# Two pre-norm residual blocks: graph attention, then GCN with stacked LSTM

A Trainium2 kernel in raw Bass, and a series of changes to it. Each change is traced through the code, then its result is given.

The kernel normalises `x`, applies graph attention and adds the result to `xs`, then normalises again, runs two graph convolutions and an LSTM over short windows, and adds that result to `xs`. `X_GROUPS` starts its second quarter at tile 16, so `TILES` is 64 and `PAIRS` is 16. `phase_a` and `phase_b` are software pipelines over pairs; one-step LSTM windows run inside `phase_b`, and those of two to four steps then run in `ROUNDS`, with two halves (`par`) using PSUM banks 0 to 3 and 4 to 7 of `ps`. The tensor engine transposes each finished pair into the bank that `bank_out` names, the vector engine adds it to `xs`, and DMAs store it. Every engine runs its own stream, and counted semaphores order one against another.

## The inputs

The reference program's inputs, by name, type and shape:

~~~text
x: float32 [32, 256, 128]
adj: float32 [256, 256]
L0_gnn_W: float32 [128, 128]
L0_gnn_a: float32 [256, 1]
L1_gnn_Wg0: float32 [128, 128]
L1_gnn_bg0: float32 [128]
L1_gnn_Wg1: float32 [128, 128]
L1_gnn_bg1: float32 [128]
L1_gnn_Wih: float32 [4, 512, 128]
L1_gnn_Whh: float32 [4, 512, 128]
L1_gnn_bih: float32 [4, 512]
L1_gnn_bhh: float32 [4, 512]
~~~

## The kernel

This version passes the check below. Parts that the changes do not touch are left out, as marked.

~~~python
import concourse.bass as bass
from concourse import mybir
from contextlib import ExitStack
def preln_gat_gcn_lstm_kernel(
    nc: bass.Bass,
    x: bass.AP,
    adj: bass.AP,
    adj_t: bass.AP,
    w_gat: bass.AP,
    w_gat_t: bass.AP,
    a_gat: bass.AP,
    w_gcn0: bass.AP,
    b_gcn0: bass.AP,
    w_gcn1: bass.AP,
    b_gcn1: bass.AP,
    w_ih_t: bass.AP,
    w_hh_t: bass.AP,
    b_ih_t: bass.AP,
    b_hh_t: bass.AP,
    out: bass.AP,
):
    fp32 = mybir.dt.float32
    fp32r = mybir.dt.float32r
    ALU = mybir.AluOpType
    ACT = mybir.ActivationFunctionType
    B, N, D = x.shape
    P = 128
    assert D == P and N == 2 * P
    TILES = B * N // P
    PAIRS = B // 2
    NODES = B * N
    QUARTER = TILES // 4
    X_GROUPS = [(0, 4), (4, 4), (8, 8)] + [(c * QUARTER, QUARTER) for c in range(1, 4)]
    FIRST = 3
    PN = 2 * N
    EPS = 1e-5
    SLOPE = 0.2
    SLOPE_RATIO = SLOPE / (1.0 - SLOPE)
    MASKED = -1e30
    SKIPS = 4
    GCN_LOADS = 10
    GATES = 4
    I, F, G, O = range(GATES)
# ... lines 44 to 46 left out
    with ctx:
        def sb(name, shape, dt=fp32):
            return ctx.enter_context(nc.sbuf_tensor(name, shape, dt))
        def sem(name):
            return ctx.enter_context(nc.semaphore(name))
        xs = sb("xs", [P, TILES, D])
        with ExitStack() as first_skips:
            wl_of = [[first_skips.enter_context(nc.sbuf_tensor(f"wl_{part}0", [P, 2, 2, GATES * D], fp32r))]
# ... lines 55 to 62 left out
        with ExitStack() as raw:
            adj_raw = raw.enter_context(nc.sbuf_tensor("adj_raw", [P, 2, N], fp32))
            adjT_raw = raw.enter_context(nc.sbuf_tensor("adjT_raw", [P, 2, N], fp32))
# ... lines 66 to 102 left out
        with ExitStack() as early:
            def sb_early(name, shape):
                return early.enter_context(nc.sbuf_tensor(name, shape, fp32))
# ... lines 106 to 112 left out
        with ExitStack() as parts_end:
            h_lo = parts_end.enter_context(nc.sbuf_tensor("h_lo", [P, NODES], fp32r))
# ... lines 115 to 117 left out
        R_C, R_TC, R_IG, R_H = 4, 5, 6, 7
        RUN = [0, 22, 43]
        RUNS = [22, 21, 21]
        def one_row(r):
            return lw[:, 1, r, :]
        ps = ctx.enter_context(nc.psum_tensor("ps", [P, 8, 512], fp32))
# ... lines 124 to 174 left out
        one_hi = sem("one_hi")
        one_lo = sem("one_lo")
        c_gate = [sem(f"c_gate{q}") for q in range(2)]
        c_act = [sem(f"c_act{q}") for q in range(2)]
        c_h = [sem(f"c_h{q}") for q in range(2)]
        c_ig = [sem(f"c_ig{q}") for q in range(2)]
        c_fc = [sem(f"c_fc{q}") for q in range(2)]
        c_cell = [sem(f"c_cell{q}") for q in range(2)]
        c_hi = [sem(f"c_hi{q}") for q in range(2)]
        c_lo = [sem(f"c_lo{q}") for q in range(2)]
        d_T = sem("d_T")
        d_out = sem("d_out")
        stored = sem("stored")
        BESIDE = 4
        def ticks(eng, depth, unroll, body, first=0, beside=None, lag=0):
            def alive(t):
                return lambda s: 0 <= t - s < PAIRS
            lead = depth + 1 + (PAIRS - depth - 1) % unroll
            for t in range(first, lead):
                body(t, t, alive(t))
            with eng.Fori(0, (PAIRS - lead) // unroll) as it:
                for k in range(unroll):
                    body(it * unroll + (lead + k), lead + k, lambda s: True)
            for t in range(PAIRS, PAIRS + depth):
                body(t, t, alive(t))
                u = t - PAIRS - lag
                if beside and 0 <= u < BESIDE:
                    beside(u, u, alive(u))
        def after(eng, s, n, least=0):
            if not isinstance(n, int) or n > least:
                eng.wait_ge(s, n)
        ROUNDS = ([(2, 8 * i, 8 * i + 4) for i in range(B // 8)]
                  + [(3, (16 * i, u), (16 * i, u + 1)) for i in range(B // 16) for u in (0, 2)]
                  + [(4, 16 * i, 16 * i + 8) for i in range(B // 16)])
        LAST = 4
        END = len(ROUNDS) - 1
        WITHIN = PAIRS // 2
        HALVED = 4
        def bank_out(q):
            if q < WITHIN:
                k, par = divmod(q, 2)
                return 4 * par + F if k == 0 else 4 * (1 - par) + I
            return [G, F, O, I][q - WITHIN] if q < WITHIN + 4 else q - WITHIN
        def steps_of(r):
            return ROUNDS[r][0]
        def chunk_of(r, par):
            return ROUNDS[r][1 + par]
        def cols_of(r, par):
            if steps_of(r) == 3:
                return 16 * (RUNS[0] if chunk_of(r, par)[1] == 0 else RUNS[1])
            return 512
        def gates_of(p):
            return GATES * p - 1
        def parts_of(p):
            return p - 1 if p == LAST else p
# ... lines 230 to 237 left out
        def acts_before(r, k):
            return act_base[r] + (0 if k == 0 else GATES + 5 * (k - 1))
        def window_cols(buf, r, par, k):
            p, chunk = steps_of(r), chunk_of(r, par)
            if p == 2:
                v = buf[:, chunk * N:(chunk + 4) * N].rearrange("f (c s m) -> f c s m", s=2, m=P)
                return v[:, :, k, :]
            if p == 4:
                v = buf[:, chunk * N:(chunk + 8) * N].rearrange("f (c s m) -> f c s m", s=4, m=P)
                return v[:, :, k, :]
            b, u = chunk
            t = 3 * u + k
            first = (t % 4) * P + 2 * RUN[t // 4]
            length = 2 * (RUNS[0] if u == 0 else RUNS[1])
            return buf[:, b * N:(b + 16) * N].rearrange("f (c t) -> f c t", c=8)[:, :, first:first + length]
        def like_window(buf2d, r, par):
            cols = cols_of(r, par)
            w = P if steps_of(r) != 3 else cols // 8
            return buf2d[:, 0:cols].rearrange("f (c m) -> f c m", m=w)
        result_of = [result[:, i, :] for result in (result0, result1) for i in range(2)]
        def wl(part, p, m):
            return wl_of[part][(p - 1) // 2][:, (p - 1) % 2, m, :]
        block = ctx.enter_context(nc.Block())
        @block.sync
        def _(sp):
            for (lo, cnt), arrived in zip(X_GROUPS, x_in):
                sp.dma_start(xs[:, lo:lo + cnt, :], x_v[:, lo:lo + cnt, :]).then_inc(arrived, 16)
            sp.dma_start(wraw[:, 0], w_ih_t).then_inc(lstm_w_in, 16)
            sp.dma_start(wraw[:, 1], w_hh_t).then_inc(lstm_w_in, 16)
            sp.wait_ge(b_zero, 1)
            for l, b in enumerate((b_gcn0, b_gcn1)):
                for r in (0, 32, 64):
                    sp.dma_start(b_raw[r:r + 1, l, :], b.rearrange("(o f) -> o f", o=1)).then_inc(gcn_w_in, 16)
            for q in range(PAIRS - HALVED):
                sp.wait_ge(d_out, q + 1)
                sp.dma_start(out_v[:, q * 4:q * 4 + 4, :], xs[:, q * 4:q * 4 + 4, :]).then_inc(stored, 16)
            for q in range(PAIRS - HALVED, PAIRS):
                sp.wait_ge(d_out, q + 1)
                sp.dma_start(out_v[:, q * 4:q * 4 + 2, :], xs[:, q * 4:q * 4 + 2, :]).then_inc(stored, 16)
            sp.wait_ge(stored, 16 * (PAIRS + HALVED))
        @block.gpsimd
        def _(pool):
            n = 0
            def done(ins):
                nonlocal n
                n += 1
                ins.then_inc(pool_step, 1)
                pool.wait_ge(pool_step, n)
            done(nc.gpsimd.memset(ident[:, :], 0.0))
            nc.gpsimd.affine_select(out=ident[:, :], in_=ident[:, :], compare_op=ALU.not_equal, fill=1.0, base=0,
                                    pattern=[[-1, P]], channel_multiplier=1).then_inc(ident_ok, 1)
            done(nc.gpsimd.memset(b_raw[:, :, :], 0.0))
# ... lines 290 to 293 left out
            done(nc.gpsimd.memset(half[:, :], -0.5))
            def norm_scale(which, lo, cnt):
                st = stats[:, which, lo:lo + cnt, :]
                me, qe, mo, qo = st[:, :, 1], st[:, :, 2], st[:, :, 4], st[:, :, 5]
# ... lines 298 to 307 left out
                done(nc.gpsimd.tensor_tensor(sc, a, half[:, 0:cnt], ALU.pow))
                nc.gpsimd.tensor_tensor(sh, c, sc, ALU.mult).then_inc(ln_ok, cnt // 4)
                pool.wait_ge(ln_ok, which * PAIRS + (lo + cnt) // 4)
            for c, (lo, cnt) in enumerate(X_GROUPS):
                pool.wait_ge(stats_ok, lo + cnt)
                norm_scale(0, lo, cnt)
                if c == FIRST:
# ... lines 315 to 351 left out
            def split_weights(p, m):
                i, j = (p - 1) // 2, (p - 1) % 2
                for c in range(2):
                    g = slice(c * 2 * D, (c + 1) * 2 * D)
                    done(nc.gpsimd.tensor_copy(wl_of[0][i][:, j, m, g], wraw[:, m, p - 1, g]))
                    ins = nc.gpsimd.tensor_tensor(wl_of[1][i][:, j, m, g], wraw[:, m, p - 1, g],
                                                  wl_of[0][i][:, j, m, g].bitcast(fp32), ALU.subtract)
                ins.then_inc(wl_ok, 1)
            pool.wait_ge(lstm_w_in, 32)
            split_weights(1, 0)
            pool.wait_ge(wl_ok, 1)
            for c in range(4):
                pool.wait_ge(stats_ok, TILES + (c + 1) * QUARTER)
                norm_scale(1, c * QUARTER, QUARTER)
            pool.wait_ge(one_lo, 1)
            for n_, (p, m) in enumerate((p, m) for p in range(2, SKIPS + 1) for m in range(2)):
                split_weights(p, m)
                pool.wait_ge(wl_ok, n_ + 2)
        @block.scalar
        def _(act):
# ... lines 372 to 381 left out
            nc.scalar.activation(warm[:, :], ident[:, 0:1], ACT.Relu)
            def normalise(which, q, which_tiles, s_v):
                for k in which_tiles:
                    i = q * 4 + k
                    ins = nc.scalar.activation(v_norm[:, k, :],
                                               xs[:, bass.ds(i, 1), :].rearrange("p o f -> p (o f)"), ACT.Relu,
                                               scale=scale[:, which, bass.ds(i, 1)],
                                               bias=shift[:, which, bass.ds(i, 1)])
                ins.then_inc(s_v, 1)
            def first_norm(t, ph, live):
                if live(0):
                    if isinstance(t, int):
                        act.wait_ge(ln_ok, t + 1 if t < 7 else PAIRS)
                    after(act, a_T, t, 0)
                    normalise(0, t, range(4), a_v)
            def early_a(t, ph, live):
                if live(1):
                    act.wait_ge(a_W, t)
                    after(act, a_att, t - 4, 0)
                    nc.scalar.activation(
                        wh[:, (ph - 1) % 4, :, 0:D + 2].rearrange("p (b u) f -> p b u f", b=2),
                        psW.rearrange("p b (u f) -> p b u f", u=2), ACT.Copy).then_inc(a_wh, 1)
                if live(0):
                    act.wait_ge(a_T, t + 1)
                    after(act, a_S, t, 0)
                    nc.scalar.activation(hT[:, :], psT, ACT.Relu).then_inc(a_hT, 1)
                if live(2):
                    m = (ph - 2) % 4
                    act.wait_ge(a_bias, t - 1)
                    after(act, a_PT, t - 5, 0)
                    for k in range(4):
                        ins = nc.scalar.activation(prob[:, m, k], score[:, m, k], ACT.Exp, scale=1.0 - SLOPE,
                                                   bias=ebias[:, m, k:k + 1])
                    ins.then_inc(a_exp, 1)
            def late_a(t, ph, live):
                if live(3):
                    act.wait_ge(a_PT, t - 2)
                    after(act, a_att, t - 3, 0)
                    nc.scalar.activation(pT[:, :, :].rearrange("p k i -> p (k i)"),
                                         psPT.rearrange("p b n -> p (b n)"), ACT.Copy).then_inc(a_pT, 1)
            def phase_a(t, ph, live):
                behind = (t - 1, ph - 1, lambda s: live(s + 1))
                early_a(*behind)
                first_norm(t, ph, live)
                late_a(*behind)
                if isinstance(t, int) and t == 4:
                    act.wait_ge(rs_ps, 1)
                    nc.scalar.activation(rs_raw[:, :], ps[:, 7, 0:N], ACT.Copy).then_inc(rs_read, 1)
            act.wait_ge(ones_ok, 1)
            def phase_b(t, ph, live):
                if live(6):
                    act.wait_ge(one_cell, t - 5)
                    nc.scalar.activation(one_row(R_TC), one_row(R_C), ACT.Tanh).then_inc(one_act, 1)
                if live(5):
                    for j, g in enumerate((I, G, O)):
                        act.wait_ge(one_gate, t * 3 + (j + 1 - 15))
                        if g == O:
                            after(act, one_h, t - 5, 0)
                        nc.scalar.activation(one_row(g), ps[:, 4 + g, :], ACT.Tanh if g == G else ACT.Sigmoid,
                                             bias=bl[:, g:g + 1]).then_inc(one_act, 1)
                for s in (4, 3, 2, 1):
                    if not live(s):
                        continue
                    act.wait_ge(b_mm[s], t - s + 1)
                    if s == 4:
                        dst = h_hi[:, bass.ds((t - 4) * PN, PN)]
                    else:
                        dst = s_hi[:, s, :]
                        after(act, b_mm[s + 1], t - s, 0)
                    nc.scalar.activation(dst, ps[:, s - 1, :], ACT.Copy if s in (1, 3) else ACT.Relu).then_inc(b_hi[s], 1)
                if live(0):
                    after(act, b_lo[0], t, 0)
                    if isinstance(t, int) and t == 0:
                        act.wait_ge(a_T, PAIRS)
                    act.wait_ge(ln_ok, t + (PAIRS + 1))
                    normalise(1, t, range(4), b_v)
            ticks(act, 5, 4, phase_a, beside=phase_b, lag=1)
            ticks(act, 6, 1, phase_b, first=BESIDE)
            act.wait_ge(wl_ok, 2 * SKIPS - 1)
            def cell_tanh(r, k, par):
                cols = cols_of(r, par)
                act.wait_ge(c_cell[par], h_base[r] + k + 1)
                nc.scalar.activation(lw[:, par, R_TC, 0:cols], lw[:, par, R_C, 0:cols], ACT.Tanh
                                     ).then_inc(c_act[par], 1)
            def gate(r, k, par, g):
                p, cols = steps_of(r), cols_of(r, par)
                j = ([I, G, O] if k == 0 else [I, G, F, O]).index(g)
                before = 0 if k == 0 else 3 + 4 * (k - 1)
                act.wait_ge(c_gate[par], gate_base[r] + before + j + 1)
                if k == 0 and g == O and r > 0:
                    act.wait_ge(c_h[par], h_base[r])
                nc.scalar.activation(lw[:, par, g, 0:cols], ps[:, 4 * par + g, 0:cols],
                                     ACT.Tanh if g == G else ACT.Sigmoid,
                                     bias=bl[:, (p - 1) * GATES + g:(p - 1) * GATES + g + 1]
                                     ).then_inc(c_act[par], 1)
            for r in range(len(ROUNDS)):
                p = steps_of(r)
# ... lines 479 to 483 left out
                else:
                    act.wait_ge(one_h, PAIRS)
                for g in (I, G, O):
                    gate(r, 0, 1, g)
                cell_tanh(r, 0, 1)
                for k in range(1, p):
                    for par in range(2):
                        for g in (I, G, F, O):
                            gate(r, k, par, g)
                        if (k, par) != (p - 1, 1):
                            cell_tanh(r, k, par)
            cell_tanh(len(ROUNDS) - 1, LAST - 1, 1)
            for q in range(PAIRS - HALVED, PAIRS):
                act.wait_ge(d_out, q + 1)
                act.dma_start(out_v[:, q * 4 + 2:q * 4 + 4, :], xs[:, q * 4 + 2:q * 4 + 4, :]).then_inc(stored, 16)
        @block.vector
        def _(dve):
            def first_statistics(c, part=0):
                dve.wait_ge(x_in[c], 16)
                for k in range(min(8, X_GROUPS[c][1])):
                    i = X_GROUPS[c][0] + part * 8 + k
                    nc.vector.bn_stats(stats[:, 0, i, :], xs[:, i, :]).then_inc(stats_ok, 1)
            first_statistics(0)
            first_statistics(1)
            dve.wait_ge(wa_ps, 1)
            nc.vector.tensor_scalar(wext[:, D + 1:D + 2], ps[:, 0, 0:1], -1.0, None, ALU.mult)
            nc.vector.tensor_scalar(wext[:, 0:1], ps[:, 0, 0:1], 1.0 - SLOPE, None, ALU.mult)
            nc.vector.tensor_copy(wa2[:, :], ps[:, 0, 1:2].to_broadcast([P, P])).then_inc(wa_ok, 1)
            first_statistics(2)
            dve.wait_ge(adj_in, 16)
            nc.vector.tensor_scalar(adj_neg[:, :, :], adj_raw[:, :, :], 0.0, MASKED, ALU.is_equal, ALU.mult
                                    ).then_inc(adj_neg_ok, 1)
            first_statistics(FIRST, 0)
            first_statistics(FIRST, 1)
            def phase_a(t, ph, live):
                def statistics(k):
                    if live(5):
                        if k == 0:
                            dve.wait_ge(a_x1, (t - 5) * 2 + 2)
                        i = (t - 5) * 4 + k
                        nc.vector.bn_stats(stats[:, 1, bass.ds(i, 1), :].rearrange("p o s -> p (o s)"),
# ... lines 525 to 528 left out
                def scores(k):
                    b, u, m = k // 2, k % 2, (ph - 1) % 4
                    return nc.vector.tensor_tensor_reduce(
                        out=score[:, m, k], in0=psS[:, b * N:(b + 1) * N], in1=adj_neg[:, u, :],
                        scale=SLOPE_RATIO, scalar=-3e38, op0=ALU.add, op1=ALU.max, accum_out=m2[:, m, k:k + 1])
                def row_maximum(k):
# ... lines 535 to 538 left out
                    elif k == 1:
                        dve.wait_ge(low_ok, t - 1)
                        nc.vector.scalar_tensor_tensor(ebias[:, m, :], m2[:, m, :], -1.0 / SLOPE_RATIO, low[:, :],
                                                       ALU.mult, ALU.min).then_inc(a_bias, 1)
                if isinstance(t, int) and t == 1:
                    dve.wait_ge(adj_neg_ok, 1)
                if live(1):
                    dve.wait_ge(a_S, t)
                for k in range(4):
                    if live(2):
# ... lines 549 to 555 left out
                if live(1):
                    dve.wait_ge(a_wh, t)
                    dve.wait_ge(a_t, t)
                    for k in range(4):
                        m, b = (ph - 1) % 4, k // 2
# ... lines 561 to 581 left out
            def phase_b(t, ph, live):
                if live(6):
                    hi, lo = (h[:, bass.ds((t - 6) * PN, PN)] for h in (h_hi, h_lo))
                    dve.wait_ge(one_act, t * 4 - 20)
                    after(dve, one_lo, t - 6, 0)
                    o, tc = (one_row(n_).rearrange("p (b j m) -> p j b m", b=2, j=4) for n_ in (O, R_TC))
                    to = one_row(R_H).rearrange("p (j m) -> p j m", j=4)
                    for q in range(3):
                        run = slice(RUN[q], RUN[q] + RUNS[q])
                        run2 = slice(2 * RUN[q], 2 * (RUN[q] + RUNS[q]))
                        ins = nc.vector.tensor_tensor(to[:, :, run2].rearrange("p j (a b) -> p j b a", b=2),
                                                      o[:, :, :, run], tc[:, :, :, run], ALU.mult)
                    ins.then_inc(one_h, 1)
                    dve.wait_ge(one_h, t - 5)
                    nc.vector.tensor_copy(hi, one_row(R_H)).then_inc(one_hi, 1)
                if live(5):
                    dve.wait_ge(one_act, t * 4 - 18)
                    nc.vector.tensor_tensor(one_row(R_C), one_row(I), one_row(G), ALU.mult).then_inc(one_cell, 1)
                if live(6):
                    dve.wait_ge(one_hi, t - 5)
                    nc.vector.tensor_tensor(lo, one_row(R_H), hi.bitcast(fp32), ALU.subtract).then_inc(one_lo, 1)
                for s in (4, 3, 2, 1):
                    if not live(s):
                        continue
                    dve.wait_ge(b_hi[s], t - s + 1)
                    if s == 4:
                        hi = h_hi[:, bass.ds((t - 4) * PN, PN)]
                        dst = h_lo[:, bass.ds((t - 4) * PN, PN)]
                    else:
                        hi, dst = s_hi[:, s, :], s_lo[:, s, :]
                        after(dve, b_mm[s + 1], t - s, 0)
                    if s in (1, 3):
                        ins = nc.vector.tensor_tensor(dst, ps[:, s - 1, :], hi.bitcast(fp32), ALU.subtract)
                    else:
                        ins = nc.vector.scalar_tensor_tensor(dst, ps[:, s - 1, :], 0.0, hi.bitcast(fp32), ALU.max,
                                                             ALU.subtract)
                    ins.then_inc(b_lo[s], 1)
                if live(0):
                    v = v_norm[:, :, :].rearrange("p k f -> p (k f)")
                    dve.wait_ge(b_v, t + 1)
                    after(dve, b_mm[1], t, 0)
                    nc.vector.tensor_copy(s_hi[:, 0, :], v).then_inc(b_hi[0], 1)
                    dve.wait_ge(b_hi[0], t + 1)
                    nc.vector.tensor_tensor(s_lo[:, 0, :], v, s_hi[:, 0, :].bitcast(fp32),
                                            ALU.subtract).then_inc(b_lo[0], 1)
            ticks(dve, 5, 4, phase_a, beside=phase_b)
            ticks(dve, 6, 1, phase_b, first=BESIDE)
            def row(r, par, n_):
                return lw[:, par, n_, 0:cols_of(r, par)]
            def acts(r, k, par, n_):
                dve.wait_ge(c_act[par], acts_before(r, k) + n_)
            def places(r, k, par):
                cols = cols_of(r, par)
                if k < steps_of(r) - 1:
                    return s_hi[:, par, 0:cols], s_lo[:, par, 0:cols], lambda v: v[:, 0:cols]
                return (window_cols(h_hi, r, par, k), window_cols(h_lo, r, par, k),
                        lambda v: like_window(v, r, par))
            def part_hi(r, k, par):
                hi, lo, shaped = places(r, k, par)
                acts(r, k, par, GATES if k == 0 else 5)
                nc.vector.tensor_tensor(hi, shaped(lw[:, par, O, :]), shaped(lw[:, par, R_TC, :]), ALU.mult
                                        ).then_inc(c_hi[par], 1)
            def full_h(r, k, par):
                nc.vector.tensor_tensor(row(r, par, R_H), row(r, par, O), row(r, par, R_TC), ALU.mult
                                        ).then_inc(c_h[par], 1)
            def part_lo(r, k, par):
                hi, lo, shaped = places(r, k, par)
                dve.wait_ge(c_hi[par], part_base[r] + k + 1)
                dve.wait_ge(c_h[par], h_base[r] + k + 1)
                nc.vector.tensor_tensor(lo, shaped(lw[:, par, R_H, :]), hi.bitcast(fp32), ALU.subtract
                                        ).then_inc(c_lo[par], 1)
            def to_result(r, par, k, ins_of):
                to = result_of[chunk_of(r, par) // 8].rearrange("f (c b t) -> f c b t", c=4, b=2)
                for q in range(3):
                    run = slice(2 * RUN[q], 2 * (RUN[q] + RUNS[q]))
                    ins = ins_of(to[:, :, :, 4 * q + k:N:12],
                                 lambda v: v[:, :, run].rearrange("f c (a b) -> f c b a", b=2))
                return ins
            def result_h(r, par):
                acts(r, LAST - 1, par, 5)
                o, tc = (like_window(lw[:, par, n_, :], r, par) for n_ in (O, R_TC))
                to_result(r, par, LAST - 1, lambda to, part: nc.vector.tensor_tensor(to, part(o), part(tc), ALU.mult)
                          ).then_inc(c_h[par], 1)
            def join(r, k, par):
                hi, lo = (window_cols(h, r, par, k).bitcast(fp32) for h in (h_hi, h_lo))
                to_result(r, par, k, lambda to, part: nc.vector.tensor_tensor(to, part(hi), part(lo), ALU.add))
# ... lines 668 to 672 left out
                    return
                nc.vector.tensor_tensor(ig, row(r, par, I), row(r, par, G), ALU.mult).then_inc(c_ig[par], 1)
                acts(r, k, par, 3)
                nc.vector.tensor_tensor(c, row(r, par, F), c, ALU.mult).then_inc(c_fc[par], 1)
                if (k, par) != (steps_of(r) - 1, 1) or r == END:
                    cell_sum(r, k, par)
            def cell_sum(r, k, par):
                c, ig = row(r, par, R_C), row(r, par, R_IG)
                dve.wait_ge(c_ig[par], fc_base[r] + k)
                dve.wait_ge(c_fc[par], fc_base[r] + k)
                nc.vector.tensor_tensor(c, c, ig, ALU.add).then_inc(c_cell[par], 1)
            def add_pair(q):
                dve.wait_ge(d_T, q + 1)
                xq = xs[:, q * 4:q * 4 + 4, :].rearrange("p k f -> p (k f)")
                nc.vector.tensor_tensor(xq, ps[:, bank_out(q), :], xq, ALU.add).then_inc(d_out, 1)
            for r in range(len(ROUNDS)):
                p = steps_of(r)
                q = steps_of(r - 1) if r > 0 else None
                cell(r, 0, 0)
                if q:
                    cell_sum(r - 1, q - 1, 1)
                part_hi(r, 0, 0)
                full_h(r, 0, 0)
                if r == END:
                    add_pair(0)
# ... lines 698 to 714 left out
                        elif r == END and (k, par) != (LAST - 1, 1):
                            add_pair(2 * k + par + 1)
                        if (k, par) == (LAST - 1, 0):
                            result_h(r, par)
                        elif (k, par) != (p - 1, 1):
                            part_hi(r, k, par)
                            full_h(r, k, par)
                            part_lo(r, k, par)
                        if r == END and (k, par) == (0, 1):
                            add_pair(2)
            result_h(END, 1)
            for q in range(WITHIN, PAIRS):
                add_pair(q)
        @block.tensor
        def _(pe):
            def turns(n_):
                pe.wait_ge(ident_ok, 1)
                for k in range(n_):
                    nc.tensor.transpose(ps[:, 7, (k % 4) * P:(k % 4 + 1) * P], ident[:, :], ident[:, :])
            turns(12)
            pe.wait_ge(gat_w_in, 32)
            nc.tensor.matmul(ps[:, 0, 0:2], wt[:, :], a12[:, :], start=True, stop=True).then_inc(wa_ps, 1)
            turns(16)
            pe.wait_ge(wa_ok, 1)
            pe.wait_ge(wext_in, 16)
            def adj_row_sums():
                pe.wait_ge(ones_ok, 1)
                pe.wait_ge(adjT_ok, 1)
                for j in range(4):
                    u, part = j % 2, (adjT_hi, adjT_lo)[j // 2]
                    ins = nc.tensor.matmul(ps[:, 7, 0:N], ones[:, :], part[:, u, :], start=(j == 0), stop=(j == 3))
                ins.then_inc(rs_ps, 1)
            def phase_a(t, ph, live):
                if isinstance(t, int) and t == 3:
                    adj_row_sums()
                if live(1):
                    pe.wait_ge(a_hT, t)
                    after(pe, a_wh, t - 1, 0)
                    for k in range(4):
                        ins = nc.tensor.matmul(psW[:, k // 2, (k % 2) * (D + 2):(k % 2 + 1) * (D + 2)],
                                               hT[:, k * P:(k + 1) * P], wext[:, :], start=True, stop=True)
                    ins.then_inc(a_W, 1)
                    after(pe, a_z, t - 1, 0)
                    nc.tensor.matmul(psS, wa2[:, :], hT[:, :], start=True, stop=True).then_inc(a_S, 1)
                if live(0):
                    pe.wait_ge(a_v, t + 1)
                    after(pe, a_hT, t, 0)
                    for k in range(4):
                        ins = nc.tensor.transpose(psT[:, k * P:(k + 1) * P], v_norm[:, k, :], ident[:, :])
                    ins.then_inc(a_T, 1)
                if live(4):
                    if isinstance(t, int) and t == 4:
                        pe.wait_ge(rs_read, 1)
                    pe.wait_ge(a_pT, t - 3)
                    after(pe, a_x1, (t - 4) * 2, 0)
                    for b in range(2):
                        for ui in range(2):
                            for uj in range(2):
                                ins = nc.tensor.matmul(psA[:, b, ui * (D + 2):(ui + 1) * (D + 2)],
                                                       pT[:, 2 * b + uj, ui * P:(ui + 1) * P],
                                                       wh[:, (ph - 4) % 4, 2 * b + uj, 1:D + 3],
                                                       start=(uj == 0), stop=(uj == 1))
                    ins.then_inc(a_att, 1)
                if live(3):
                    pe.wait_ge(a_exp, t - 2)
                    after(pe, a_pT, t - 3, 0)
                    for k in range(4):
                        b, ui = k // 2, k % 2
                        for uj in range(2):
                            ins = nc.tensor.transpose(psPT[:, b, uj * N + ui * P:uj * N + (ui + 1) * P],
                                                      prob[:, (ph - 3) % 4, k, uj * P:(uj + 1) * P], ident[:, :])
                    ins.then_inc(a_PT, 1)
            def product(dst, w, v, start, stop):
                for n_, (a, b) in enumerate(((w[0], v[0]), (w[1], v[0]), (w[0], v[1]))):
                    ins = nc.tensor.matmul(dst, a, b, start=start and n_ == 0, stop=stop and n_ == 2)
                return ins
            def parts(s):
                return s_hi[:, s, :], s_lo[:, s, :]
            def phase_b(t, ph, live):
                if live(5):
                    if isinstance(t, int) and t == 5:
                        pe.wait_ge(a_pT, PAIRS)
                        pe.wait_ge(a_x1, 2 * PAIRS)
                        pe.wait_ge(wl_ok, 1)
                    pe.wait_ge(b_lo[4], t - 4)
                    after(pe, one_act, t * 4 - 21, 0)
                    c = bass.ds((t - 5) * PN, PN)
                    for g in (I, G, O):
                        w = slice(g * D, (g + 1) * D)
                        product(ps[:, 4 + g, :], (wl(0, 1, 0)[:, w], wl(1, 1, 0)[:, w]), (h_hi[:, c], h_lo[:, c]),
                                True, True).then_inc(one_gate, 1)
                for s in (4, 3, 2, 1):
                    if not live(s):
                        continue
                    after(pe, b_lo[s], t - s, 0)
                    if isinstance(t, int) and t == s:
                        pe.wait_ge((a_hT, a_wh, a_wh, a_z)[s - 1], PAIRS)
                    pe.wait_ge(b_lo[s - 1], t - s + 1)
                    hi, lo = parts(s - 1)
                    if isinstance(t, int) and t == 2 and s == 2:
                        pe.wait_ge(b_ok, 1)
                    if isinstance(t, int) and t == 4 and s == 4:
                        pe.wait_ge(adjP_ok, 1)
                    a_hi, a_lo = (adjP_hi, adjP_lo) if s == 4 else (adjT_hi, adjT_lo)
                    if s == 2:
                        product(ps[:, s - 1, :], (wg_hi[:, 0, :], wg_lo[:, 0, :]), (hi, lo), True, False)
                        if isinstance(t, int) and t == 2:
                            pe.wait_ge(rs_ok, 1)
                        ins = nc.tensor.matmul(ps[:, s - 1, :], b0_parts[:, :], rs_parts[:, :, :].rearrange("p b n -> p (b n)"),
                                               start=False, stop=True)
                    elif s == 3:
                        nc.tensor.matmul(ps[:, s - 1, :], ones[:, :], b1_parts[:, :, :].rearrange("p k f -> p (k f)"),
                                         start=True, stop=False)
                        for k in range(4):
                            c = slice(k * P, (k + 1) * P)
                            ins = product(ps[:, s - 1, c], (hi[:, c], lo[:, c]), (wg_hi[:, 1, :], wg_lo[:, 1, :]),
                                          False, k == 3)
                    else:
                        for b in range(2):
                            for u in range(2):
                                c = slice((2 * b + u) * P, (2 * b + u + 1) * P)
                                ins = product(ps[:, s - 1, b * N:(b + 1) * N], (hi[:, c], lo[:, c]),
                                              (a_hi[:, u, :], a_lo[:, u, :]), u == 0, u == 1)
                    ins.then_inc(b_mm[s], 1)
            ticks(pe, 4, 4, phase_a, beside=phase_b)
            ticks(pe, 6, 1, phase_b, first=BESIDE)
            def weights(p, m, g):
                c = slice(g * D, (g + 1) * D)
                return wl(0, p, m)[:, c], wl(1, p, m)[:, c]
            def transpose_pair(q):
                for k in range(4):
                    c = (4 * (q % 4) + k) * P
                    ins = nc.tensor.transpose(ps[:, bank_out(q), k * P:(k + 1) * P], result_of[q // 4][:, c:c + P],
                                              ident[:, :])
                ins.then_inc(d_T, 1)
            for r in range(len(ROUNDS)):
                p = steps_of(r)
                if r == 0:
                    pe.wait_ge(wl_ok, 2 * SKIPS - 1)
                    for s in range(1, 5):
                        pe.wait_ge(b_lo[s], PAIRS)
                if p == 2:
                    pe.wait_ge(one_lo, 4 * r + 4)
# ... lines 858 to 861 left out
                for k in range(p):
                    for par in range(2):
                        cols = cols_of(r, par)
                        gates = [I, G, O] if k == 0 else [I, G, F, O]
                        if r == 0 and k == 0 and par == 1:
                            pe.wait_ge(one_act, 4 * PAIRS - 1)
                        seen = [I, G, O] if k == 1 else [I, G, F, O]
                        a_n = acts_before(r, k) - 1
                        v = (window_cols(h_hi, r, par, k), window_cols(h_lo, r, par, k))
                        for g in gates:
                            if g in seen and (r, k) != (0, 0):
                                pe.wait_ge(c_act[par], a_n - (len(seen) - seen.index(g)) + 1)
                            if r == END and (k, g) == (1, F):
                                pe.wait_ge(d_out, par + 1)
                            if r == END and g == I and 2 * k + par > 2:
                                pe.wait_ge(d_out, 2 * k + par)
                            ins = product(like_window(ps[:, 4 * par + g, :], r, par), weights(p, 0, g), v, True, k == 0)
                            if k == 0:
                                ins.then_inc(c_gate[par], 1)
                        if r == END:
                            q = 2 * k + par
                            if q in (0, 4):
                                pe.wait_ge(c_h[q // 4], h_base[r])
                            if k > 0:
                                pe.wait_ge(c_act[1 - par], acts_before(r, k - 1 + par) + 1)
                            transpose_pair(q)
                        if k > 0:
                            pe.wait_ge(c_hi[par], part_base[r] + k)
                            for some in ([[I, G], [F], [O]] if (r, k, par) == (END, LAST - 1, 1) else [gates]):
                                for g in some:
                                    for part in weights(p, 1, g):
                                        nc.tensor.matmul(ps[:, 4 * par + g, 0:cols], part, s_hi[:, par, 0:cols],
                                                         start=False, stop=False)
                                pe.wait_ge(c_lo[par], part_base[r] + k)
                                for g in some:
                                    nc.tensor.matmul(ps[:, 4 * par + g, 0:cols], weights(p, 1, g)[0],
                                                     s_lo[:, par, 0:cols], start=False, stop=True
                                                     ).then_inc(c_gate[par], 1)
            for q in range(WITHIN, PAIRS):
                if q == WITHIN:
                    pe.wait_ge(c_act[0], a_total - 1)
                    pe.wait_ge(c_h[0], h_total)
                if q == WITHIN + 3:
                    pe.wait_ge(d_out, WITHIN)
                if q == WITHIN + 4:
                    pe.wait_ge(c_h[1], h_total)
                transpose_pair(q)
def kernel(x, adj, L0_gnn_W, L0_gnn_a, L1_gnn_Wg0, L1_gnn_bg0, L1_gnn_Wg1, L1_gnn_bg1, L1_gnn_Wih, L1_gnn_Whh,
           L1_gnn_bih, L1_gnn_bhh):
    import numpy as np
    import concourse.bacc as bacc
    from concourse import mybir
    from concourse.bass_utils import run_bass_kernel_spmd
    x, adj, W = np.asarray(x), np.asarray(adj), np.asarray(L0_gnn_W)
    weight = lambda w: np.ascontiguousarray(np.asarray(w).transpose(2, 0, 1))
    bias = lambda b: np.ascontiguousarray(np.asarray(b).reshape(4, 4, 128).transpose(2, 0, 1))
    ins = {
        "x": x, "adj": adj, "adj_t": np.ascontiguousarray(adj.T), "w_gat": W, "w_gat_t": np.ascontiguousarray(W.T),
        "a_gat": np.ascontiguousarray(np.asarray(L0_gnn_a).reshape(2, 128).T), "w_gcn0": np.asarray(L1_gnn_Wg0), "b_gcn0": np.asarray(L1_gnn_bg0),
        "w_gcn1": np.asarray(L1_gnn_Wg1), "b_gcn1": np.asarray(L1_gnn_bg1), "w_ih_t": weight(L1_gnn_Wih),
        "w_hh_t": weight(L1_gnn_Whh), "b_ih_t": bias(L1_gnn_bih), "b_hh_t": bias(L1_gnn_bhh),
    }
    nc = bacc.Bacc("TRN2", target_bir_lowering=False, num_devices=1)
    arrays, args = {}, []
    for name, a in ins.items():
        arrays[f"in_{name}"] = a
        args.append(nc.dram_tensor(f"in_{name}", a.shape, mybir.dt.from_np(a.dtype), kind="ExternalInput").ap())
    args.append(nc.dram_tensor("result", x.shape, mybir.dt.from_np(x.dtype), kind="ExternalOutput").ap())
    preln_gat_gcn_lstm_kernel(nc, *args)
    r = run_bass_kernel_spmd(nc, [arrays], core_ids=[0])
    return r.results[0]["result"]
~~~

## The check

Each version is built for the chip and then run in the instruction-level simulator with its race detector on. The run must end, and the outputs must be finite and agree with the reference within bounds. A version can fail by a data race (a PSUM bank conflict among them), a semaphore race, a deadlock, NaN or inf, wrong values, a read of memory that it has not written, or a refusal by the build. The simulator fills memory that was never written with NaN and refuses most reads of bytes that still belong to an earlier tile.

## Change 1, to the kernel above

~~~diff
--- before.py
+++ after.py
@@ -184,6 +184,8 @@
         c_lo = [sem(f"c_lo{q}") for q in range(2)]
         d_T = sem("d_T")
         d_out = sem("d_out")
+        e_sum = sem("e_sum")
+        e_out = sem("e_out")
         stored = sem("stored")
         BESIDE = 4
         def ticks(eng, depth, unroll, body, first=0, beside=None, lag=0):
@@ -209,7 +211,12 @@
         LAST = 4
         END = len(ROUNDS) - 1
         WITHIN = PAIRS // 2
-        HALVED = 4
+        SUMMED = [8, 9, 15]
+        HALVED = [12, 13, 15, 14]
+        def added(q):
+            if q in SUMMED:
+                return e_out, SUMMED.index(q) + 1
+            return d_out, q + 1 - sum(e < q for e in SUMMED)
         def bank_out(q):
             if q < WITHIN:
                 k, par = divmod(q, 2)
@@ -268,13 +275,14 @@
             for l, b in enumerate((b_gcn0, b_gcn1)):
                 for r in (0, 32, 64):
                     sp.dma_start(b_raw[r:r + 1, l, :], b.rearrange("(o f) -> o f", o=1)).then_inc(gcn_w_in, 16)
-            for q in range(PAIRS - HALVED):
-                sp.wait_ge(d_out, q + 1)
-                sp.dma_start(out_v[:, q * 4:q * 4 + 4, :], xs[:, q * 4:q * 4 + 4, :]).then_inc(stored, 16)
-            for q in range(PAIRS - HALVED, PAIRS):
-                sp.wait_ge(d_out, q + 1)
-                sp.dma_start(out_v[:, q * 4:q * 4 + 2, :], xs[:, q * 4:q * 4 + 2, :]).then_inc(stored, 16)
-            sp.wait_ge(stored, 16 * (PAIRS + HALVED))
+            def store(q, lo, hi):
+                sp.wait_ge(*added(q))
+                sp.dma_start(out_v[:, q * 4 + lo:q * 4 + hi, :], xs[:, q * 4 + lo:q * 4 + hi, :]).then_inc(stored, 16)
+            for q in range(PAIRS - len(HALVED)):
+                store(q, 0, 4)
+            for q in HALVED:
+                store(q, 0, 2)
+            sp.wait_ge(stored, 16 * (PAIRS + len(HALVED)))
         @block.gpsimd
         def _(pool):
             n = 0
@@ -493,8 +501,12 @@
                         if (k, par) != (p - 1, 1):
                             cell_tanh(r, k, par)
             cell_tanh(len(ROUNDS) - 1, LAST - 1, 1)
-            for q in range(PAIRS - HALVED, PAIRS):
-                act.wait_ge(d_out, q + 1)
+            for n_, q in enumerate(SUMMED):
+                act.wait_ge(e_sum, n_ + 1)
+                nc.scalar.activation(xs[:, q * 4:q * 4 + 4, :].rearrange("p k f -> p (k f)"), ps[:, bank_out(q), :],
+                                     ACT.Copy).then_inc(e_out, 1)
+            for q in HALVED:
+                act.wait_ge(*added(q))
                 act.dma_start(out_v[:, q * 4 + 2:q * 4 + 4, :], xs[:, q * 4 + 2:q * 4 + 4, :]).then_inc(stored, 16)
         @block.vector
         def _(dve):
@@ -682,7 +694,7 @@
                 dve.wait_ge(c_fc[par], fc_base[r] + k)
                 nc.vector.tensor_tensor(c, c, ig, ALU.add).then_inc(c_cell[par], 1)
             def add_pair(q):
-                dve.wait_ge(d_T, q + 1)
+                dve.wait_ge(d_T, added(q)[1])
                 xq = xs[:, q * 4:q * 4 + 4, :].rearrange("p k f -> p (k f)")
                 nc.vector.tensor_tensor(xq, ps[:, bank_out(q), :], xq, ALU.add).then_inc(d_out, 1)
             for r in range(len(ROUNDS)):
@@ -724,7 +736,8 @@
                             add_pair(2)
             result_h(END, 1)
             for q in range(WITHIN, PAIRS):
-                add_pair(q)
+                if q not in SUMMED:
+                    add_pair(q)
         @block.tensor
         def _(pe):
             def turns(n_):
@@ -897,15 +910,31 @@
                                     nc.tensor.matmul(ps[:, 4 * par + g, 0:cols], weights(p, 1, g)[0],
                                                      s_lo[:, par, 0:cols], start=False, stop=True
                                                      ).then_inc(c_gate[par], 1)
-            for q in range(WITHIN, PAIRS):
-                if q == WITHIN:
-                    pe.wait_ge(c_act[0], a_total - 1)
-                    pe.wait_ge(c_h[0], h_total)
-                if q == WITHIN + 3:
-                    pe.wait_ge(d_out, WITHIN)
-                if q == WITHIN + 4:
-                    pe.wait_ge(c_h[1], h_total)
-                transpose_pair(q)
+            def residual(q):
+                nc.tensor.matmul(ps[:, bank_out(q), :], ident[:, :], xs[:, q * 4:q * 4 + 4, :].rearrange("p k f -> p (k f)"),
+                                 start=True, stop=False)
+            def sum_pair(q):
+                for k in range(4):
+                    c = (4 * (q % 4) + k) * P
+                    ins = nc.tensor.matmul(ps[:, bank_out(q), k * P:(k + 1) * P], result_of[q // 4][:, c:c + P],
+                                           ident[:, :], start=False, stop=(k == 3))
+                ins.then_inc(e_sum, 1)
+            pe.wait_ge(c_act[0], a_total - 1)
+            residual(8)
+            pe.wait_ge(c_h[0], h_total)
+            sum_pair(8)
+            residual(9)
+            sum_pair(9)
+            transpose_pair(10)
+            pe.wait_ge(d_out, WITHIN)
+            transpose_pair(11)
+            pe.wait_ge(c_act[1], a_total - 1)
+            residual(15)
+            pe.wait_ge(c_h[1], h_total)
+            transpose_pair(12)
+            sum_pair(15)
+            transpose_pair(13)
+            transpose_pair(14)
 def kernel(x, adj, L0_gnn_W, L0_gnn_a, L1_gnn_Wg0, L1_gnn_bg0, L1_gnn_Wg1, L1_gnn_bg1, L1_gnn_Wih, L1_gnn_Whh,
            L1_gnn_bih, L1_gnn_bhh):
     import numpy as np
~~~

The change sums pairs 8, 9 and 15 on the tensor engine with `residual` and `sum_pair`, has the scalar engine copy them to `xs`, and reorders the last stores. Two things are to be checked: whether each bank that `residual` starts has had its earlier contents read, and whether the `d_T`, `d_out` and `e_out` counts from `added` match the order in which pairs are produced.

`residual(8)` and `residual(9)` start banks 2 and 1 behind `pe.wait_ge(c_act[0], a_total - 1)`, the wait that guards half 0's gate banks in the kernel above. Bank 7 is half 1's O bank; `residual(15)` has the same count on `c_act[1]`, and both halves issue the same activations per step. Of these banks only 1 held an earlier pair, 0, and its F gate waits for `d_out` first. `residual` uses `start=True` over 512 columns; the four `start=False` matmuls of `sum_pair` then add, as the Trainium skill's PSUM page states for set bits. `e_sum` rises on the last.

The rounds bring `d_T` to 8, and pairs 10, 11, 12, 13, 14 bring it to 9 through 13. `added` returns 9 through 13 for them, and the vector engine adds them in that order, so `d_out` agrees. Pairs 8, 9, 15 are summed and copied in that order: `e_sum` and `e_out` run 1, 2, 3. Pair 11 reuses bank 0 after `d_out` is 8. Stores number 12 + 4 + 4 = 20, matching the last wait.

Verdict: it passes the check.

Result: the version passed the check.

## Change 2, on top of change 1

~~~diff
--- before.py
+++ after.py
@@ -427,10 +427,16 @@
                     after(act, a_att, t - 3, 0)
                     nc.scalar.activation(pT[:, :, :].rearrange("p k i -> p (k i)"),
                                          psPT.rearrange("p b n -> p (b n)"), ACT.Copy).then_inc(a_pT, 1)
+            def second_norm(t):
+                act.wait_ge(ln_ok, t + (PAIRS + 1))
+                normalise(1, t, range(4), b_v)
             def phase_a(t, ph, live):
                 behind = (t - 1, ph - 1, lambda s: live(s + 1))
                 early_a(*behind)
                 first_norm(t, ph, live)
+                if isinstance(t, int) and t == PAIRS:
+                    act.wait_ge(a_T, PAIRS)
+                    second_norm(0)
                 late_a(*behind)
                 if isinstance(t, int) and t == 4:
                     act.wait_ge(rs_ps, 1)
@@ -457,15 +463,12 @@
                         dst = s_hi[:, s, :]
                         after(act, b_mm[s + 1], t - s, 0)
                     nc.scalar.activation(dst, ps[:, s - 1, :], ACT.Copy if s in (1, 3) else ACT.Relu).then_inc(b_hi[s], 1)
-                if live(0):
-                    after(act, b_lo[0], t, 0)
-                    if isinstance(t, int) and t == 0:
-                        act.wait_ge(a_T, PAIRS)
-                    act.wait_ge(ln_ok, t + (PAIRS + 1))
-                    normalise(1, t, range(4), b_v)
+                if live(0) and not (isinstance(t, int) and t == 0):
+                    act.wait_ge(b_lo[0], t)
+                    second_norm(t)
             ticks(act, 5, 4, phase_a, beside=phase_b, lag=1)
             ticks(act, 6, 1, phase_b, first=BESIDE)
-            act.wait_ge(wl_ok, 2 * SKIPS - 1)
+            act.wait_ge(wl_ok, 2)
             def cell_tanh(r, k, par):
                 cols = cols_of(r, par)
                 act.wait_ge(c_cell[par], h_base[r] + k + 1)
~~~

The change moves the first `second_norm` into the scalar engine's `phase_a` at `t == PAIRS` and lowers its `wl_ok` wait before the rounds to 2. Two things are to be checked: whether `second_norm(0)` writes `v_norm` after its last transpose with a `ln_ok` count reachable at that point, and whether the scalar engine's `lw` writes in the rounds remain ordered after every `split_weights`.

The transposes that read the first-pass `v_norm` raise `a_T` once per pair, and `act.wait_ge(a_T, PAIRS)` stands before `second_norm(0)`, so all 16 have finished when it is overwritten. Tick 16 is an integer tick after the `Fori`; the branch runs once, `phase_b` skips 0, and `b_v` gets 1 + 15. The wait wants `ln_ok` at 17. The groups of `X_GROUPS` give 1 + 1 + 2 + 4 + 4 + 4 = 16; `norm_scale(1, 0, 16)` lifts it to 20, behind `stats_ok` at 64 + 16. Between the two, the printed pool code waits for `lstm_w_in`, which loads issued without a wait raise, and for its own `wl_ok`. Those 16 statistics belong to vector ticks 5 to 8. Tick 8 asks for `a_wh` at 8, which scalar tick 9 produces, so they need nothing from scalar tick 16 on.

`split_weights` raises `wl_ok` once for `(1, 0)` and six times after, 7 in all. In round 0 the tensor engine holds `pe.wait_ge(wl_ok, 2 * SKIPS - 1)`, which is 7, ahead of its products. `gate` waits on `c_gate`, which those products raise, and `cell_tanh` on `c_cell`, formed from those gates. The rounds' `lw` writes thus follow all seven.

Verdict: it passes the check.

Result: the version passed the check.

## Change 3, on top of change 1

~~~diff
--- before.py
+++ after.py
@@ -736,8 +736,7 @@
                             add_pair(2)
             result_h(END, 1)
             for q in range(WITHIN, PAIRS):
-                if q not in SUMMED:
-                    add_pair(q)
+                add_pair(q)
         @block.tensor
         def _(pe):
             def turns(n_):
@@ -747,7 +746,7 @@
             turns(12)
             pe.wait_ge(gat_w_in, 32)
             nc.tensor.matmul(ps[:, 0, 0:2], wt[:, :], a12[:, :], start=True, stop=True).then_inc(wa_ps, 1)
-            turns(16)
+            turns(28)
             pe.wait_ge(wa_ok, 1)
             pe.wait_ge(wext_in, 16)
             def adj_row_sums():
@@ -803,6 +802,12 @@
                 return ins
             def parts(s):
                 return s_hi[:, s, :], s_lo[:, s, :]
+            def weights(p, m, g):
+                c = slice(g * D, (g + 1) * D)
+                return wl(0, p, m)[:, c], wl(1, p, m)[:, c]
+            def gate_of_window(r, k, par, g, stop):
+                v = (window_cols(h_hi, r, par, k), window_cols(h_lo, r, par, k))
+                return product(like_window(ps[:, 4 * par + g, :], r, par), weights(steps_of(r), 0, g), v, True, stop)
             def phase_b(t, ph, live):
                 if live(5):
                     if isinstance(t, int) and t == 5:
~~~

The change makes the vector engine call `add_pair` for every pair from `WITHIN` on, lengthens a `turns` call to 28, and defines `weights` and `gate_of_window` ahead of the tensor engine's `phase_b`. Two things are to be checked: whether `add_pair` on the `SUMMED` pairs is ordered against `sum_pair` and the scalar engine's copy into `xs`, and whether each `d_out` count from `added` still implies that pair `q` is finished.

`sum_pair(8)` writes bank 2 and raises `e_sum`, which the scalar engine awaits before copying into `xs`. The vector loop now calls `add_pair(8)`. `added(8)` is `(e_out, 1)`, and `add_pair` keeps only the 1, so its wait is for `d_T` at 1, which `transpose_pair(0)` supplied during the last round. `result_h(END, 1)` just before it depends on scalar work that reaches back to gate matmuls; `residual(8)` and `sum_pair(8)` stand after those on the tensor engine and do not touch `d_T`. The vector read of bank 2 is therefore unordered against the four matmuls of `sum_pair(8)` on the same partitions.

The same addition writes `xs` tiles 32 to 35, which `residual(8)` reads and the scalar copy overwrites, also unordered.

`d_out` is a further fault: `add_pair(8)` is the ninth addition, yet `added(10)` lets pair 10 be stored at 9. That count rises only when the addition completes, after its read of bank 2, so the bank is met first. `turns(28)` only writes bank 7 at the start, and the new helpers issue nothing.

Verdict: it fails with a data race.

Result: the version failed with a data race.

~~~text
PsumBankConflict: PSUM bank conflict (core 0): DVE READ(ps) and the earlier PE WRITE(ps) both use PSUM bank 2, partitions 0-31, and nothing orders them: the earlier instruction is PE instruction #2326 and engine DVE is only synchronized with PE instructions through #2321. Two engines may not access one 2048-byte PSUM bank within the same 32-partition quadrant at the same time, reads included and whether or not their bytes overlap (here partitions 0-127 on PE and 0-127 on DVE): the bank is one single-ported RAM per partition and the hardware does not arbitrate. On trn2 the NEFF runs to completion and NRT reports TRAINIUM_NC_ERROR_TYPE_PSUM_COLLISION (NRT_EXEC_COMPLETED_WITH_ERR, code 1004), a colliding read can return corrupted data and a colliding Activation or DVE write is mostly dropped; measured for every pairing of a PE write, an Activation read or write and a DVE read or write in one block, clean across quadrants and across banks. Order the two with a semaphore wait, or put them on different banks. (neuron-cc's scheduler fences such pairs, in a pass concourse does not run; Tile serializes the accesses to each PSUM bank.)
[cut]
~~~
